# A change to a kernel

A Trainium2 kernel in Tile. Each change is traced through the code before it is run; then its result is given, and at the end why.

## The inputs

From the reference program:

~~~python
kernel_name = 'mk_seq_preln_d1_jaxref_r4_762ed8'
~~~

The reference program's inputs, by name, type and shape:

~~~text
L0_attn_x: float32 [8, 512, 256]
L0_attn_fWin: float32 [256, 1160]
L0_attn_fconvw: float32 [4, 1, 640]
L0_attn_fconvb: float32 [640]
L0_attn_fdtb: float32 [8]
L0_attn_fAlog: float32 [8]
L0_attn_fD: float32 [8]
L0_attn_fnormw: float32 [512]
L0_attn_fWout: float32 [512, 256]
L0_attn_bWin: float32 [256, 1160]
L0_attn_bconvw: float32 [4, 1, 640]
L0_attn_bconvb: float32 [640]
L0_attn_bdtb: float32 [8]
L0_attn_bAlog: float32 [8]
L0_attn_bD: float32 [8]
L0_attn_bnormw: float32 [512]
L0_attn_bWout: float32 [512, 256]
L0_attn_Wo: float32 [512, 256]
L0_attn_bo: float32 [256]
L0_ffn_W: float32 [256, 256]
L0_ffn_b: float32 [256]
L0_ffn_V_r: float32 [256, 32]
L0_ffn_C: float32 [256, 32]
~~~

## The kernel

This version passes the check below. Parts that the changes do not touch are left out, as marked.

~~~python
from contextlib import ExitStack
import concourse.bass as bass
import concourse.tile as tile
from concourse import mybir
from concourse.masks import make_identity
from concourse._compat import with_exitstack
F32 = mybir.dt.float32
AF = mybir.ActivationFunctionType
ALU = mybir.AluOpType
PSUM = bass.MemoryType.PSUM
DRAM = bass.MemoryType.DRAM
P = 128
NB, L, DM = 8, 512, 256
NC = L // P
DI = 512
NS = 64
NH, HD = 8, 64
NK = DM // P
NBLK = DI // P
DPROJ = 2 * DI + 2 * NS + NH
XBC0, DT0 = DI, 2 * DI + 2 * NS
NSG = 2
R = 32
EPS = 1e-5
LOG1P_TERMS = 9
@with_exitstack
def tile_bimamba_ffn(
    ctx: ExitStack,
    tc: tile.TileContext,
    x: bass.AP,
    win: bass.AP,
    conv: bass.AP,
    heads: bass.AP,
    normw: bass.AP,
    wout_t: bass.AP,
    wo: bass.AP,
    bo: bass.AP,
    w_t: bass.AP,
    b_ffn: bass.AP,
    v_t: bass.AP,
    c_t: bass.AP,
# ... lines 42 to 47 stand in the diff
    p_seed = ctx.enter_context(tc.tile_pool(name="p_seed", bufs=1, space=PSUM))
    p_proj = ctx.enter_context(tc.tile_pool(name="p_proj", bufs=3, space=PSUM))
    p_tr = ctx.enter_context(tc.tile_pool(name="p_tr", bufs=2, space=PSUM))
    p_y = ctx.enter_context(tc.tile_pool(name="p_y", bufs=2, space=PSUM))
    xin = ctx.enter_context(tc.tile_pool(name="xin", bufs=2))
    seqp = ctx.enter_context(tc.tile_pool(name="seq", bufs=2))
    small = ctx.enter_context(tc.tile_pool(name="small", bufs=2))
    convp = ctx.enter_context(tc.tile_pool(name="conv", bufs=2))
    chp = ctx.enter_context(tc.tile_pool(name="chunk", bufs=2))
    outp = ctx.enter_context(tc.tile_pool(name="outp", bufs=2))
    def ps(p, shape, name):
        return p.tile(shape, F32, name=name, tag=p.name)
    xt = {}
    def load(b, chunks=1):
        xt[b] = xin.tile([P, NC, DM], F32, name=f"x_{b}", tag="x")
        for c in range(0, NC, NC // chunks):
            cs = slice(c, c + NC // chunks)
            sp.dma_start(out=xt[b][:, cs], in_=x[b].rearrange("(c p) d -> p c d", p=P)[:, cs])
    win_sb = const.tile([P, 2, NK, DT0], F32, name="win_sb")
    wdt = const.tile([P, NK, 184], F32, name="wdt")
    conv_sb = const.tile([P, 2, NBLK + 1, 5], F32, name="conv_sb")
    normw_sb = const.tile([P, 2, NBLK], F32, name="normw_sb")
    bo_sb = const.tile([P, DM], F32, name="bo_sb")
    bf_sb = const.tile([P, DM], F32, name="bf_sb")
    dcol = const.tile([P, 2, NBLK], F32, name="dcol")
    dtb_col = const.tile([P, 1], F32, name="dtb_col")
    a_col = const.tile([P, 1], F32, name="a_col")
    def load_win(d, cols):
        sp.dma_start(out=win_sb[:, d, :, cols], in_=win[d].rearrange("(k p) n -> p k n", p=P)[:, :, cols])
    load(0, NC)
    for d in range(2):
        act.dma_start(out=conv_sb[:, d], in_=conv[d].rearrange("(k p) j -> p k j", p=P))
    load_win(0, slice(XBC0, DT0))
    load(1)
    load_win(1, slice(XBC0, DT0))
    pool.memset(wdt, 0.0)
    for d in range(2):
        act.dma_start(
            out=wdt[:, :, 56 + 64 * d:64 + 64 * d],
            in_=win[d].rearrange("(k p) n -> p k n", p=P)[:, :, DT0:DT0 + NH],
        )
        rows = slice(d * 64, (d + 1) * 64)
        for to, j in ((dtb_col, 0), (a_col, 1)):
            act.dma_start(
                out=to[rows, :], in_=heads[j, d].unsqueeze(0).unsqueeze(2).to_broadcast([NC * NSG, NH, 1])
            )
    for d in range(2):
        load_win(d, slice(0, XBC0))
    for d in range(2):
        sp.dma_start(out=normw_sb[:, d], in_=normw[d].rearrange("(k p) -> p k", p=P))
        for two in range(2):
            sp.dma_start(
                out=dcol[two * HD:(two + 1) * HD, d, :],
                in_=heads[2, d].rearrange("(k two) -> two k", two=2)[two:two + 1, :].to_broadcast([HD, NBLK]),
            )
# ... lines 103 to 110 stand in the diff
    pool.memset(zeros, 0.0)
    neghalf = const.tile([P, NC], F32, name="neghalf")
    pool.memset(neghalf, -0.5)
    samed = const.tile([P, P], F32, name="samed")
    pool.memset(samed, 0.0)
    pool.memset(samed[:64, :64], 1.0)
# ... lines 117 to 124 stand in the diff
        pool.memset(cbd[i], 0.0)
    wy = const.tile([P, 2, NBLK, DM], F32, name="wy")
    wf = const.tile([P, NK, DM], F32, name="wf")
    staged = {}
    def load_weights():
        for d in range(2):
            wot = chp.tile([P, NK, DI], F32, name=f"wot{d}", tag="lam", bufs=6)
            sp.dma_start(out=wot, in_=wout_t[d].rearrange("(k p) n -> p k n", p=P))
            wo_sb = chp.tile([P, NK, DM], F32, name=f"wo_sb{d}", tag="yg", bufs=12)
            sp.dma_start(out=wo_sb, in_=wo[d * DM:(d + 1) * DM].rearrange("(k p) n -> p k n", p=P))
            staged[d] = wot, wo_sb
        wt_sb = chp.tile([P, NK, DM], F32, name="wt_sb", tag="yg", bufs=12)
        sp.dma_start(out=wt_sb, in_=w_t.rearrange("(k p) n -> p k n", p=P))
        vt_sb = outp.tile([R, DM], F32, name="vt_sb", tag="xh2")
        sp.dma_start(out=vt_sb, in_=v_t)
        ct_sb = outp.tile([R, DM], F32, name="ct_sb", tag="xh2")
        sp.dma_start(out=ct_sb, in_=c_t)
        staged["ffn"] = wt_sb, vt_sb, ct_sb
        sp.dma_start(out=bo_sb, in_=bo.to_broadcast([P, DM]))
        sp.dma_start(out=bf_sb, in_=b_ffn.to_broadcast([P, DM]))
    def prepare_wy(d):
        wot, wo_sb = staged[d]
        for blk in range(NBLK):
            pw = ps(p_y, [P, DM], f"pwy_{d}_{blk}")
            for k in range(NK):
                pe.matmul(
                    pw, lhsT=wot[:, k, blk * P:(blk + 1) * P], rhs=wo_sb[:, k, :],
                    start=(k == 0), stop=(k == NK - 1),
                )
            act.activation(wy[:, d, blk, :], pw, AF.Copy, scale=normw_sb[:, d, blk:blk + 1])
    def prepare_wf():
        wt_sb, vt_sb, ct_sb = staged["ffn"]
        for k in range(NK):
# ... lines 158 to 169 stand in the diff
        nm = small.tile([P, n], F32, name=f"{name}_nm", tag=f"lnnm{n}")
        pool.tensor_scalar(rs, mv[:, :, 1], 1.0, EPS, ALU.mult, ALU.add)
        pool.tensor_tensor(rs, rs, neghalf[:, :n], ALU.pow)
        pool.tensor_tensor(nm, mv[:, :, 0], rs, ALU.mult)
# ... lines 174 to 188 stand in the diff
        pt = ps(p_tr, [P, L], f"pxh_{b}_{k}")
        for c in range(NC):
            pe.transpose(pt[:, c * P:(c + 1) * P], xt[b][:, c, k * P:(k + 1) * P], ident)
        act.copy(seq[b]["xhT"][:, k, :], pt)
        if k == NK - 1:
            xt.pop(b)
# ... lines 195 to 249 stand in the diff
        pt = ps(p_tr, [P, 2, P], f"pdw_{b0}")
        pe.transpose(pt[:, 0, :], dt, ident)
        pe.transpose(pt[:, 1, :], wl, ident)
        g["dw"] = sm("dw", b0, (P, 2, P), bufs=2)
        act.copy(g["dw"], pt)
        last = sm("last", b0, (P, 64))
        act.activation(last[F], fold[F], AF.Copy, scale=dec[F, P - 1:P])
        act.activation(last[W], fold[W], AF.Copy, scale=dec[W, 0:1])
        pt = ps(p_tr, [P, NC, NSG * NH], f"ptot_{b0}")
        pe.matmul(pt.rearrange("p c j -> p (c j)"), lhsT=samed, rhs=last, start=True, stop=True)
        g["tot"] = sm("tot", b0, (P, NC, NSG * NH), bufs=2)
        act.copy(g["tot"][F], pt[F])
        act.copy(g["tot"][W], pt[W, ::-1, :])
    class Block:
        def __init__(self, b, d, blk):
            self.b, self.d, self.blk, self.s = b, d, blk, seq[b]
        def project(self):
            b, d, blk, s = self.b, self.d, self.blk, self.s
            if ("xc", d) not in s and blk < NBLK:
                s["xc", d] = seqp.tile([P, NBLK, L], F32, name=f"xc_{b}_{d}", tag="xc", bufs=4)
            c0 = XBC0 + blk * P
            pp = self.pp = ps(p_proj, [P, L], f"pp_{b}_{d}_{blk}")
            for k in range(NK):
                pe.matmul(
                    pp, lhsT=win_sb[:, d, k, c0:c0 + P], rhs=s["xhT"][:, k, :],
                    start=(k == 0), stop=(k == NK - 1),
                )
            if blk == NBLK:
# ... lines 278 to 285 stand in the diff
                if self.d:
                    to, of = of, to
                dve.scalar_tensor_tensor(
                    self.acc[:, to], self.pp[:, of], self.w[:, 3 - j:4 - j], self.acc[:, to],
                    ALU.mult, ALU.add,
                )
        def silu(self):
            b, d, s = self.b, self.d, self.s
            if self.blk < NBLK:
                act.activation(self.acc, self.acc, AF.Silu)
                return
            if "bb" not in s:
                s["bb"] = seqp.tile([P, NC, P], F32, name=f"bb_{b}", tag="bb")
                s["cc"] = seqp.tile([P, NC, P], F32, name=f"cc_{b}", tag="cc")
            bs, cs = slice(0, NS), slice(NS, P)
            for to, rows in ((s["bb"], bs), (cbd[b % 2][:, :, d, :], cs), (s["cc"], cs)):
                half = to[d * NS:(d + 1) * NS]
                act.activation(
                    half if d == 0 else half[:, ::-1, :],
                    self.acc[rows, :].rearrange("p (c t) -> p c t", c=NC), AF.Silu,
                )
    def tokenwise_b(b):
        s = seq[b]
        pt = ps(p_tr, [P, NC, P], f"pbn_{b}")
        for c in range(NC - 1):
            pe.transpose(pt[:, c, :], s["bb"][:, c, :], ident)
        s["bn"] = seqp.tile([P, NC - 1, P], F32, name=f"bn_{b}", tag="bn")
        act.copy(s["bn"], pt[:, :NC - 1, :])
    def hb(ap):
        return ap.rearrange("p (h e) -> p h e", h=NH)
    class Pair:
        def __init__(self, b, c):
            self.b, self.c, self.s = b, c, seq[b]
            self.cn = (c, NC - 1 - c)
            self.tcol = [slice(n * P, (n + 1) * P) for n in self.cn]
            self.name = f"{b}_{c}"
            self.r0 = [d * 64 + (n * NSG + self.s["i"]) * NH for d, n in enumerate(self.cn)]
            self.xdt, self.xw = {}, {}
        def tile(self, tag, shape, bufs=2, d=""):
            return chp.tile(list(shape), F32, name=f"{tag}_{self.name}_{d}", tag=tag, bufs=bufs)
        def fetch(m):
            m.lam = [m.tile("lam", (P, NH, P), 6, d) for d in range(2)]
            for d in range(2):
                sp.dma_start(out=m.lam[d].rearrange("p h t -> p (h t)"), in_=m.spread("dat", d, P))
        def fetch_dec(m):
            if m.c:
                m.dec = m.tile("dec", (P, NH, P))
                for d in range(2):
                    sp.dma_start(
                        out=m.dec[d * NS:(d + 1) * NS].rearrange("p h t -> p (h t)"),
                        in_=m.spread("dec", d, NS),
                    )
        def spread(m, key, d, rows):
            of = m.s["g"][key][m.r0[d]:m.r0[d] + NH, :]
            return of.rearrange("h t -> (h t)").unsqueeze(0).to_broadcast([rows, NH * P])
        def scale_c(m):
            if m.c:
                pool.tensor_tensor(
                    m.dec, m.dec, m.s["cc"][:, m.c, :].unsqueeze(1).to_broadcast([P, NH, P]), ALU.mult
                )
        def scan(m, d):
            for a in range(2):
                lam = m.lam[d].rearrange("p (a h) t -> p a (h t)", a=2)[:, a, :]
                sd = seed
                if d:
                    lam, sd = lam[:, ::-1], seed[:, ::-1]
                dve.tensor_tensor_scan(lam, lam, sd, 0.0, ALU.mult, ALU.add)
        def turn(m, d):
            pt = ps(p_tr, [P, DI], f"pxs_{m.name}_{d}")
            for blk in range(NBLK):
                pe.transpose(pt[:, blk * P:(blk + 1) * P], m.s["xc", d][:, blk, m.tcol[d]], ident)
            m.xw[d] = m.tile("xs", (P, DI), 4, d)
            act.copy(m.xw[d], pt)
        def scale_x(m, d):
            dw = m.s["g"]["dw"]
            cols = slice(m.r0[d], m.r0[d] + NH)
            m.xdt[d] = m.tile("xdt", (P, DI), 4, d)
            for j, to in ((0, m.xdt[d]), (1, m.xw[d])):
                if j == 0 or m.c < NC - 1:
                    pool.tensor_tensor(
                        hb(to), hb(m.xw[d]), dw[:, j, cols].unsqueeze(2).to_broadcast([P, NH, HD]), ALU.mult
                    )
        def cb(m):
            m.pcb = ps(p_tr, [P, 2, P], f"cb_{m.name}")
            pe.matmul(
                m.pcb.rearrange("p d t -> p (d t)"), lhsT=m.s["bb"][:, m.c, :],
                rhs=cbd[m.b % 2][:, m.c].rearrange("p d t -> p (d t)"), start=True, stop=True,
            )
        def mix(m, d):
            dve.tensor_tensor(
                m.lam[d], m.lam[d], m.pcb[:, d, :].unsqueeze(1).to_broadcast([P, NH, P]), ALU.mult
            )
        def skip(m, d):
            yg = m.s["yg", d, m.cn[d]] = m.tile("yg", (P, NBLK, P), 12, d)
            for blk in range(NBLK):
                act.activation(
                    yg[:, blk, :], m.s["xc", d][:, blk, m.tcol[d]], AF.Copy, scale=dcol[:, d, blk:blk + 1]
                )
        def gate(m, d):
            if d == 0:
                m.sz = m.tile("sz", (P, 2, NBLK, P))
            pz = ps(p_proj, [P, NBLK, P], f"pz_{m.name}_{d}")
            for blk in range(NBLK):
                for k in range(NK):
                    pe.matmul(
# ... lines 391 to 397 stand in the diff
                m.h_new = m.tile("h", (P, DI))
                pool.tensor_tensor(
                    hb(m.h_new), hb(m.s["h"]), tot.unsqueeze(2).to_broadcast([P, NH, HD]), ALU.mult
                )
        def outputs(m):
            m.py = [ps(p_y, [P, NBLK, P], f"py_{m.name}_{d}") for d in range(2)]
            def add(d, h, lhsT, rhs, first, last):
                blk, two = divmod(h, 2)
                pe.matmul(
                    m.py[d][two * HD:(two + 1) * HD, blk, :], lhsT=lhsT, rhs=rhs, start=first, stop=last,
                    skip_group_check=True,
                )
            order = [(d, 2 * blk + two) for blk in range(NBLK) for d in range(2) for two in range(2)]
            if m.c:
                for d, h in order:
                    rows = slice(d * NS, (d + 1) * NS)
                    add(d, h, m.s["h"][rows, h * HD:(h + 1) * HD], m.dec[rows, h, :], h < 2, False)
            for d in range(2):
                for h in range(NH):
                    add(d, h, m.xdt[d][:, h * HD:(h + 1) * HD], m.lam[d][:, h, :], m.c == 0 and h < 2, h >= NH - 2)
# ... lines 418 to 424 stand in the diff
            if m.c == 0:
                m.h_new = m.tile("h", (P, DI))
                act.copy(m.h_new, pst)
            else:
                dve.tensor_tensor(m.h_new, m.h_new, pst, ALU.add)
            m.s["h"] = m.h_new
# ... lines 431 to 452 stand in the diff
            self.rows = slice(c * P, (c + 1) * P)
        def load(t):
            t.x1 = outp.tile([P, 1, DM], F32, name=f"x1_{t.name}", tag="x1", bufs=4)
            sp.dma_start(out=t.x1[:, 0, :], in_=x[t.b, t.rows, :])
        def bias1(t):
            pool.tensor_tensor(t.x1[:, 0, :], t.x1[:, 0, :], bo_sb, ALU.add)
        def project(t):
            t.pm = ps(p_proj if t.b == NB - 1 else p_y, [P, 2, DM], f"pm_{t.name}")
            for d in range(2):
                yg = t.s.pop(("yg", d, t.c))
                for blk in range(NBLK):
                    pe.matmul(
                        t.pm[:, d, :], lhsT=yg[:, blk, :], rhs=wy[:, d, blk, :],
                        start=(blk == 0), stop=(blk == NBLK - 1),
                    )
        def residual(t):
            for d in range(2):
# ... lines 470 to 480 stand in the diff
            for k in range(NK):
                pe.transpose(pt[:, k, :], t.xh[:, k * P:(k + 1) * P], ident)
# ... lines 483 to 518 stand in the diff
    pairs = {i: Pair(*order[i]) for i in range(2)}
    for i in range(2):
# ... lines 521 to 540 stand in the diff
            k += m
# ... lines 542 to 560 stand in the diff
        when(begun(i - 2), "store")
        for j in range(n):
# ... lines 563 to 652 stand in the diff
    from concourse.bass_utils import run_bass_kernel_spmd
    g = {k: np.asarray(v) for k, v in inputs.items()}
    def both(name):
        return [g[f"L0_attn_f{name}"], g[f"L0_attn_b{name}"]]
    arrays = {
        "x": g["L0_attn_x"],
        "win": np.stack(both("Win")),
        "conv": np.stack(
            [np.concatenate([w[:, 0, :].T, b[:, None]], axis=1) for w, b in zip(both("convw"), both("convb"))]
        ),
        "heads": np.stack([np.stack(both(n)) for n in ("dtb", "Alog", "D")]),
        "normw": np.stack(both("normw")),
        "wout_t": np.stack([w.T for w in both("Wout")]),
        "wo": g["L0_attn_Wo"],
# ... lines 667 to 674 left out
    args = [
        nc.dram_tensor(k, v.shape, mybir.dt.from_np(v.dtype), kind="ExternalInput").ap()
        for k, v in arrays.items()
    ]
    args.append(nc.dram_tensor("out_0_dram", (NB, L, DM), F32, kind="ExternalOutput").ap())
# ... lines 680 to 683 left out
~~~

## The check

Each version is built for the chip and then run in the instruction-level simulator with its race detector on. The run must end, and the outputs must be finite and agree with the reference within bounds. A version can fail by a data race, a semaphore race, a deadlock, NaN or inf, wrong values, a read of memory that it has not written, or a refusal by the build. The simulator fills memory that was never written with NaN and refuses most reads of bytes that still belong to an earlier tile. Tile gives a tile its slot at its first write; tiles of one tag take their slots in the order in which the code first writes them, while other ready work may be reordered; a deadlock over slots is found when the kernel is built.

## Change 1, to the kernel above

~~~diff
--- before.py
+++ after.py
@@ -42,6 +42,18 @@
     out: bass.AP,
 ):
     nc = tc.nc
+    traced = nc.cur_bb.bb.instructions
+    pinned = {"upto": len(traced)}
+    def pin():
+        for i in traced[pinned["upto"]:]:
+            if i.engine in pinned:
+                tc.add_manual_dep(
+                    i, pinned[i.engine].name,
+                    mybir.DependencyInfo(mybir.DependencyClass.NoSync, mybir.DependencyReason.DATA),
+                    reason="order",
+                )
+            pinned[i.engine] = i
+        pinned["upto"] = len(traced)
     pe, dve, act, pool, sp = nc.tensor, nc.vector, nc.scalar, nc.gpsimd, nc.sync
     const = ctx.enter_context(tc.tile_pool(name="const", bufs=1))
     dram = ctx.enter_context(tc.tile_pool(name="dram", bufs=2, space=DRAM))
@@ -103,8 +115,6 @@
     ident = const.tile([P, P], F32, name="ident")
     make_identity(nc, ident)
     seed = p_seed.tile([P, NC * P], F32, name="seed")
-    for j in range(NC):
-        dve.tensor_copy(seed[:, j * P:(j + 1) * P], ident)
     ones = const.tile([P, 1], F32, name="ones")
     pool.memset(ones, 1.0)
     zeros = const.tile([P, P], F32, name="zeros")
@@ -117,8 +127,6 @@
     pool.memset(samed[64:, 64:], 1.0)
     fold = const.tile([P, 64], F32, name="fold")
     pool.tensor_tensor(fold, ident[:, :64], ident[:, 64:], ALU.add)
-    act.activation(a_col, a_col, AF.Exp)
-    dve.tensor_scalar(a_col, a_col, -1.0, None, ALU.mult)
     cbd = []
     for i in range(2):
         cbd.append(const.tile([P, NC, 2, P], F32, name=f"cbd{i}"))
@@ -158,12 +166,13 @@
             pw = ps(p_y, [P, DM], f"pwf_{k}")
             pe.matmul(pw, lhsT=vt_sb[:, k * P:(k + 1) * P], rhs=ct_sb, start=True, stop=True)
             dve.tensor_tensor(wf[:, k, :], pw, wt_sb[:, k, :], ALU.add)
-    def statistics(src, n, name):
-        st = small.tile([P, n, 6], F32, name=f"{name}_st", tag=f"st{n}")
-        mv = small.tile([P, n, 2], F32, name=f"{name}_mv", tag=f"mv{n}")
-        for c in range(n):
-            dve.bn_stats(st[:, c, :], src[:, c, :])
-            dve.bn_aggr(mv[:, c, :], st[:, c, :])
+    def statistics(src, n, name, only=None, mv=None):
+        if mv is None:
+            mv = small.tile([P, n, 2], F32, name=f"{name}_mv", tag=f"mv{n}")
+        for c in range(n) if only is None else only:
+            st = small.tile([P, 6], F32, name=f"{name}_st{c}", tag="st", bufs=4)
+            dve.bn_stats(st, src[:, c, :])
+            dve.bn_aggr(mv[:, c, :], st)
         return mv
     def scales(mv, n, name):
         rs = small.tile([P, n], F32, name=f"{name}_rs", tag=f"lnrs{n}")
@@ -174,15 +183,16 @@
         pool.tensor_scalar(nm, nm, -1.0, None, ALU.mult)
         return rs, nm
     seq = {b: {} for b in range(NB)}
-    def norm1(b, at_once=NC):
-        xh = xt[b]
-        for c0 in range(0, NC, at_once):
-            name = f"ln1_{b}_{c0}"
-            rs, nm = scales(statistics(xh[:, c0:c0 + at_once], at_once, name), at_once, name)
-            for c in range(at_once):
-                act.activation(
-                    xh[:, c0 + c, :], xh[:, c0 + c, :], AF.Identity, bias=nm[:, c:c + 1], scale=rs[:, c:c + 1]
-                )
+    def stats1(b, c0):
+        seq[b]["mv"] = statistics(xt[b], NC, f"ln1_{b}", range(c0, c0 + 2), seq[b].get("mv"))
+    def scales1(b):
+        seq[b]["rsnm"] = scales(seq[b].pop("mv"), NC, f"ln1_{b}")
+    def norm1(b):
+        rs, nm = seq[b].pop("rsnm")
+        for c in range(NC):
+            act.activation(
+                xt[b][:, c, :], xt[b][:, c, :], AF.Identity, bias=nm[:, c:c + 1], scale=rs[:, c:c + 1]
+            )
     def turn1(b, k):
         if k == 0:
             seq[b]["xhT"] = seqp.tile([P, NK, L], F32, name=f"xhT_{b}", tag="xhT", bufs=3)
@@ -195,55 +205,66 @@
     def sm(name, b0, shape=(P, P), bufs=1):
         return small.tile(list(shape), F32, name=f"{name}_{b0}", tag=name, bufs=bufs)
     F, W = slice(0, 64), slice(64, P)
-    def steps(b0):
-        pd = ps(p_tr, [P, 4, P], f"pdt_{b0}")
-        v, e, z, u = (pd[:, j, :] for j in range(4))
+    def steps_v(b0):
+        pd = ps(p_tr, [P, P], f"pdt_{b0}")
         n = 0
         for i in range(NSG):
             for c in range(NC):
                 w0 = 56 - (c * NSG + i) * NH
                 for k in range(NK):
                     pe.matmul(
-                        v, lhsT=wdt[:, k, w0:w0 + P], rhs=seq[b0 + i]["xhT"][:, k, c * P:(c + 1) * P],
+                        pd, lhsT=wdt[:, k, w0:w0 + P], rhs=seq[b0 + i]["xhT"][:, k, c * P:(c + 1) * P],
                         start=(n == 0), stop=(n == NSG * NC * NK - 1),
                     )
                     n += 1
-        r, dt, dec, wl = (sm(k, b0) for k in ("r", "dt", "dec", "wl"))
-        act.activation(v, v, AF.Identity, bias=dtb_col[:, 0:1])
-        act.activation(e, v, AF.Abs)
-        act.activation(e, e, AF.Exp, scale=-1.0)
-        dve.tensor_scalar(z, e, 2.0, None, ALU.add)
-        dve.reciprocal(r, z)
-        dve.tensor_tensor(z, e, r, ALU.mult)
-        act.activation(u, z, AF.Square)
-        dve.tensor_scalar(v, v, 0.0, None, ALU.max)
-        pol = r
-        dve.tensor_scalar(pol, u, 1.0 / (2 * LOG1P_TERMS - 1), None, ALU.mult)
-        for j in range(LOG1P_TERMS - 2, 0, -1):
-            dve.scalar_tensor_tensor(pol, pol, 1.0 / (2 * j + 1), u, ALU.add, ALU.mult)
-        dve.scalar_tensor_tensor(pol, pol, 1.0, z, ALU.add, ALU.mult)
-        dve.scalar_tensor_tensor(dt, pol, 2.0, v, ALU.mult, ALU.add)
-        pda = u
-        dve.tensor_scalar(pda, dt, a_col[:, 0:1], -1e30, ALU.mult, ALU.max)
-        act.activation(pda, pda, AF.Exp)
-        da = r
-        act.copy(da, pda)
-        dve.tensor_tensor_scan(dec[F], pda[F], zeros[F], 1.0, ALU.mult, ALU.add)
-        dve.tensor_tensor_scan(dec[W, ::-1], pda[W, ::-1], zeros[W], 1.0, ALU.mult, ALU.add)
-        dve.memset(wl[F, P - 1:P], 1.0)
-        dve.memset(wl[W, 0:1], 1.0)
-        dve.tensor_tensor_scan(wl[F, P - 2::-1], pda[F, P - 1:0:-1], zeros[F, 1:], 1.0, ALU.mult, ALU.add)
-        dve.tensor_tensor_scan(wl[W, 1:], pda[W, :P - 1], zeros[W, 1:], 1.0, ALU.mult, ALU.add)
-        pool.tensor_tensor(wl, wl, dt, ALU.mult)
-        dve.memset(da[F, 0:1], 0.0)
-        dve.memset(da[W, P - 1:P], 0.0)
-        g = {"rows": (dt, wl, dec)}
-        g["dat"] = dram.tile([P, P], F32, name=f"dat_{b0}", tag="dat")
-        g["dec"] = dram.tile([P, P], F32, name=f"dec_{b0}", tag="dec")
-        sp.dma_start(out=g["dat"], in_=da)
-        sp.dma_start(out=g["dec"], in_=dec)
-        for i in range(NSG):
-            seq[b0 + i]["g"], seq[b0 + i]["i"] = g, i
+        v = sm("v", b0)
+        act.activation(v, pd, AF.Identity, bias=dtb_col[:, 0:1])
+        return v
+    class Steps:
+        def __init__(self, b0, v):
+            self.b0, self.v = b0, v
+            self.r, self.dt, self.dec, self.wl = (sm(k, b0) for k in ("r", "dt", "dec", "wl"))
+        def begin(m):
+            pzu = ps(p_tr, [P, 2, P], f"pzu_{m.b0}")
+            m.z, m.u = pzu[:, 0, :], pzu[:, 1, :]
+            act.activation(m.u, m.v, AF.Abs)
+            act.activation(m.u, m.u, AF.Exp, scale=-1.0)
+        def ratio(m):
+            dve.tensor_scalar(m.z, m.u, 2.0, None, ALU.add)
+            dve.reciprocal(m.r, m.z)
+            dve.tensor_tensor(m.z, m.u, m.r, ALU.mult)
+            act.activation(m.u, m.z, AF.Square)
+        def series(m):
+            pol, u = m.r, m.u
+            dve.tensor_scalar(pol, u, 1.0 / (2 * LOG1P_TERMS - 1), None, ALU.mult)
+            for j in range(LOG1P_TERMS - 2, 0, -1):
+                dve.scalar_tensor_tensor(pol, pol, 1.0 / (2 * j + 1), u, ALU.add, ALU.mult)
+            dve.scalar_tensor_tensor(pol, pol, 1.0, m.z, ALU.add, ALU.mult)
+            dve.tensor_scalar(u, m.v, 0.0, None, ALU.max)
+            dve.scalar_tensor_tensor(m.dt, pol, 2.0, u, ALU.mult, ALU.add)
+            dve.tensor_scalar(u, m.dt, a_col[:, 0:1], -1e30, ALU.mult, ALU.max)
+            act.activation(u, u, AF.Exp)
+            m.da = m.v
+            act.copy(m.da, u)
+        def decays(m):
+            dec, wl, da, u = m.dec, m.wl, m.da, m.u
+            dve.memset(wl[F, P - 1:P], 1.0)
+            dve.memset(wl[W, 0:1], 1.0)
+            dve.tensor_tensor_scan(wl[F, P - 2::-1], u[F, P - 1:0:-1], zeros[F, 1:], 1.0, ALU.mult, ALU.add)
+            dve.tensor_tensor_scan(wl[W, 1:], u[W, :P - 1], zeros[W, 1:], 1.0, ALU.mult, ALU.add)
+            dve.memset(da[F, 0:1], 0.0)
+            dve.memset(da[W, P - 1:P], 0.0)
+            dve.tensor_tensor_scan(dec[F], u[F], zeros[F], 1.0, ALU.mult, ALU.add)
+            dve.tensor_tensor_scan(dec[W, ::-1], u[W, ::-1], zeros[W], 1.0, ALU.mult, ALU.add)
+            g = {"rows": (m.dt, wl, dec)}
+            g["dat"] = dram.tile([P, P], F32, name=f"dat_{m.b0}", tag="dat")
+            g["dec"] = dram.tile([P, P], F32, name=f"dec_{m.b0}", tag="dec")
+            sp.dma_start(out=g["dat"], in_=da)
+            sp.dma_start(out=g["dec"], in_=dec)
+            for i in range(NSG):
+                seq[m.b0 + i]["g"], seq[m.b0 + i]["i"] = g, i
+        def weigh(m):
+            pool.tensor_tensor(m.wl, m.wl, m.dt, ALU.mult)
     def steps_by_token(b0):
         g = seq[b0]["g"]
         dt, wl, dec = g.pop("rows")
@@ -278,8 +299,9 @@
                 self.acc = convp.tile([P, L], F32, name=f"acc_{b}_{d}", tag="acc")
             else:
                 self.acc = s["xc", d][:, blk, :]
-            w = self.w = conv_sb[:, d, blk, :]
-            act.activation(self.acc, pp, AF.Identity, bias=w[:, 4:5], scale=w[:, 3:4])
+            self.w = conv_sb[:, d, blk, :]
+        def tap(self):
+            act.activation(self.acc, self.pp, AF.Identity, bias=self.w[:, 4:5], scale=self.w[:, 3:4])
         def convolve(self):
             for j in range(1, 4):
                 to, of = slice(j, L), slice(0, L - j)
@@ -391,7 +413,9 @@
                         pz[:, blk, :], lhsT=win_sb[:, d, k, blk * P:(blk + 1) * P],
                         rhs=m.s["xhT"][:, k, m.tcol[d]], start=(k == 0), stop=(k == NK - 1),
                     )
-            act.activation(m.sz[:, d], pz, AF.Silu)
+            m.pz = pz
+        def gate_silu(m, d):
+            act.activation(m.sz[:, d], m.pz, AF.Silu)
         def decay_state(m):
             if 0 < m.c < NC - 1:
                 tot = m.s["g"]["tot"][:, m.c, m.s["i"] * NH:(m.s["i"] + 1) * NH]
@@ -418,7 +442,7 @@
         def add_state(m):
             if m.c == NC - 1:
                 return
-            pst = ps(p_y, [P, DI], f"pst_{m.name}")
+            pst = ps(p_proj, [P, DI], f"pst_{m.name}")
             for d in range(2):
                 rows = slice(d * NS, (d + 1) * NS)
                 pe.matmul(pst[rows, :], lhsT=m.s["bn"][:, m.c, rows], rhs=m.xw[d], start=True, stop=True)
@@ -431,22 +455,26 @@
         def evict(m, d):
             yg = m.s["yg", d, m.cn[d]]
             dve.tensor_tensor(yg, m.py[d], yg, ALU.add)
+        def times_gate(m, d):
+            yg = m.s["yg", d, m.cn[d]]
             pool.tensor_tensor(yg, yg, m.sz[:, d], ALU.mult)
         def square(m, d):
             act.activation(m.sz[:, d], m.s["yg", d, m.cn[d]], AF.Square)
+        def norm_sum(m):
+            m.ss = ps(p_tr, [P, 2], f"ss_{m.name}")
+            for d in range(2):
+                pe.matmul(m.ss[:, d:d + 1], lhsT=m.sz[:, d, 0, :], rhs=ones, start=True, stop=True)
+        def norm_mean(m):
+            m.rs = small.tile([P, 2], F32, name=f"rms_{m.name}", tag="rms", bufs=8)
+            dve.tensor_scalar(m.rs, m.ss, 1.0 / DI, EPS, ALU.mult, ALU.add)
+        def norm_power(m):
+            pool.tensor_tensor(m.rs, m.rs, neghalf[:, :2], ALU.pow)
+            for d in range(2):
+                m.s["rs", d, m.cn[d]] = m.rs[:, d:d + 1]
         def presum(m):
             sq = m.sz
             pool.tensor_tensor(sq[:, :, :2], sq[:, :, :2], sq[:, :, 2:], ALU.add)
             pool.tensor_tensor(sq[:, :, 0], sq[:, :, 0], sq[:, :, 1], ALU.add)
-        def rms(m):
-            ss = ps(p_tr, [P, 2], f"ss_{m.name}")
-            for d in range(2):
-                pe.matmul(ss[:, d:d + 1], lhsT=m.sz[:, d, 0, :], rhs=ones, start=True, stop=True)
-            rs = small.tile([P, 2], F32, name=f"rms_{m.name}", tag="rms", bufs=8)
-            dve.tensor_scalar(rs, ss, 1.0 / DI, EPS, ALU.mult, ALU.add)
-            pool.tensor_tensor(rs, rs, neghalf[:, :2], ALU.pow)
-            for d in range(2):
-                m.s["rs", d, m.cn[d]] = rs[:, d:d + 1]
     class Tail:
         def __init__(self, b, c):
             self.b, self.c, self.s, self.name = b, c, seq[b], f"{b}_{c}"
@@ -470,11 +498,13 @@
                 dve.scalar_tensor_tensor(
                     t.x1[:, 0, :], t.pm[:, d, :], t.s["rs", d, t.c], t.x1[:, 0, :], ALU.mult, ALU.add
                 )
-            mv = statistics(t.x1, 1, f"ln2_{t.name}")
-            t.rs, t.nm = scales(mv, 1, f"ln2_{t.name}")
+            t.mv = statistics(t.x1, 1, f"ln2_{t.name}")
+        def scales(t):
+            t.rs, t.nm = scales(t.mv, 1, f"ln2_{t.name}")
         def norm2(t):
             t.xh = outp.tile([P, DM], F32, name=f"xh2_{t.name}", tag="xh2")
             act.activation(t.xh, t.x1[:, 0, :], AF.Identity, bias=t.nm, scale=t.rs)
+        def bias2(t):
             pool.tensor_tensor(t.x1[:, 0, :], t.x1[:, 0, :], bf_sb, ALU.add)
         def turn(t):
             pt = ps(p_tr, [P, NK, P], f"pxt_{t.name}")
@@ -483,36 +513,75 @@
             t.xT = outp.tile([P, NK, P], F32, name=f"xT_{t.name}", tag="xT")
             act.copy(t.xT, pt)
         def ffn(t):
-            pf = ps(p_y, [P, DM], f"pf_{t.name}")
+            t.pf = ps(p_y, [P, DM], f"pf_{t.name}")
             for k in range(NK):
-                pe.matmul(pf, lhsT=t.xT[:, k, :], rhs=wf[:, k, :], start=(k == 0), stop=(k == NK - 1))
-            dve.tensor_tensor(t.x1[:, 0, :], pf, t.x1[:, 0, :], ALU.add)
+                pe.matmul(t.pf, lhsT=t.xT[:, k, :], rhs=wf[:, k, :], start=(k == 0), stop=(k == NK - 1))
+        def add_ffn(t):
+            dve.tensor_tensor(t.x1[:, 0, :], t.pf, t.x1[:, 0, :], ALU.add)
         def store(t):
             sp.dma_start(out=out[t.b, t.rows, :], in_=t.x1[:, 0, :])
     blocks = [(d, blk) for blk in [NBLK, *range(NBLK)] for d in range(2)]
-    norm1(0, 1)
-    for k in range(NK):
-        turn1(0, k)
     first = {key: Block(0, *key) for key in blocks}
-    def whole(*keys):
-        for key in keys:
-            first[key].project()
-        for key in keys:
-            first[key].convolve()
-        for key in keys:
-            first[key].silu()
-    whole((0, NBLK), (0, 0))
+    xh = xt[0]
+    halves = []
+    for c0 in range(0, NC, 2):
+        mv = statistics(xh[:, c0:c0 + 2], 2, f"ln1_0_{c0}")
+        halves.append(scales(mv, 2, f"ln1_0_{c0}"))
+    for half, (rs, nm) in enumerate(halves):
+        c = 2 * half
+        act.activation(xh[:, c, :], xh[:, c, :], AF.Identity, bias=nm[:, 0:1], scale=rs[:, 0:1])
+        c += 1
+        dve.tensor_scalar(xh[:, c, :], xh[:, c, :], rs[:, 1:2], nm[:, 1:2], ALU.mult, ALU.add)
+    seq[0]["xhT"] = seqp.tile([P, NK, L], F32, name="xhT_0", tag="xhT", bufs=3)
+    pt = [ps(p_tr, [P, L], f"pxh_0_{k}") for k in range(NK)]
+    for c in range(NC):
+        for k in range(NK):
+            pe.transpose(pt[k][:, c * P:(c + 1) * P], xh[:, c, k * P:(k + 1) * P], ident)
+    act.copy(seq[0]["xhT"][:, 0, :], pt[0])
+    dve.tensor_copy(seq[0]["xhT"][:, 1, :], pt[1])
+    xt.pop(0)
+    for j in range(NC):
+        dve.tensor_copy(seed[:, j * P:(j + 1) * P], ident)
+    def projected(*key):
+        first[key].project()
+        first[key].tap()
+    projected(0, NBLK)
+    projected(0, 0)
+    projected(0, 1)
+    stats1(1, 0)
+    first[0, NBLK].convolve()
+    stats1(1, 2)
+    scales1(1)
     norm1(1)
     for k in range(NK):
         turn1(1, k)
-    steps(0)
-    whole((1, NBLK), (0, 1))
-    whole((1, 0), (1, 1))
+    first[0, NBLK].silu()
+    v = steps_v(0)
+    st = Steps(0, v)
+    st.begin()
+    act.activation(a_col, a_col, AF.Exp)
+    first[0, 0].convolve()
+    dve.tensor_scalar(a_col, a_col, -1.0, None, ALU.mult)
+    st.ratio()
+    first[0, 0].silu()
+    projected(1, NBLK)
+    first[0, 1].convolve()
+    st.series()
+    first[0, 1].silu()
+    projected(1, 0)
+    first[1, NBLK].convolve()
+    st.decays()
+    st.weigh()
+    first[1, NBLK].silu()
+    projected(1, 1)
     load_weights()
+    first[1, 0].convolve()
+    tokenwise_b(0)
     steps_by_token(0)
-    whole((0, 2), (1, 2))
-    tokenwise_b(0)
-    whole((0, 3), (1, 3))
+    first[1, 0].silu()
+    projected(0, 2)
+    first[1, 1].convolve()
+    first[1, 1].silu()
     load(2)
     order = [(b, c) for b in range(NB) for c in range(NC)]
     n = len(order)
@@ -521,20 +590,44 @@
         pairs[i].fetch()
         pairs[i].fetch_dec()
     q = pairs[0]
-    for d in range(2):
-        q.scan(d)
-        q.turn(d)
-        q.scale_x(d)
+    projected(1, 2)
+    first[0, 2].convolve()
+    first[0, 2].silu()
+    projected(0, 3)
+    first[1, 2].convolve()
+    first[1, 2].silu()
+    projected(1, 3)
+    q.scan(0)
+    first[0, 3].convolve()
+    first[0, 3].silu()
+    q.turn(0)
+    q.scale_x(0)
+    first[1, 3].convolve()
+    q.skip(0)
+    first[1, 3].silu()
+    q.gate(0)
+    q.gate_silu(0)
+    q.turn(1)
+    q.scale_x(1)
+    q.gate(1)
+    q.gate_silu(1)
     q.cb()
-    for d in range(2):
-        q.mix(d)
-        q.skip(d)
-        q.gate(d)
+    q.skip(1)
+    q.mix(0)
+    q.scan(1)
+    q.mix(1)
+    prepare_wy(0)
+    prepare_wy(1)
+    prepare_wf()
+    pin()
     todo = {}
     for b in range(1, NB):
-        share = ((b - 1, 0, 4), (b - 1, 1, 3), (b - 1, 2, 3))
-        if b > 1:
-            share = ((b - 2, 3, 2), (b - 1, 0, 3), (b - 1, 1, 3), (b - 1, 2, 2))
+        if b == 1:
+            share = ((0, 0, 4), (0, 1, 3), (0, 2, 3))
+        elif b % NSG:
+            share = ((b - 2, 3, 3), (b - 1, 0, 3), (b - 1, 1, 2), (b - 1, 2, 2))
+        else:
+            share = ((b - 2, 3, 3), (b - 1, 0, 1), (b - 1, 1, 3), (b - 1, 2, 3))
         k = 0
         for bb, c, m in share:
             todo[bb, c] = [Block(b, *blocks[k + j]) for j in range(m)]
@@ -542,19 +635,22 @@
     ends = [(b, c) for b in range(NB) for c in (1, 2, 0, 3)]
     begin = [min(j + NC - 1, n - 1 + (j % NC) // 2) if j >= n - NC else j + NC - 1 for j in range(n)]
     tails = {}
-    nothing = None
-    def when(t, what):
+    def when(t, *what):
         for one in t if isinstance(t, list) else [t]:
             if one is not None:
-                getattr(one, what)()
+                for w in what:
+                    getattr(one, w)()
     def begun(at):
         return [tails[j] for j in range(n) if begin[j] == at]
+    st = late = before = None
     for i in range(n + 3):
         p, q = pairs.get(i), pairs.get(i + 1)
         b, c = order[i] if i < n else (NB, 0)
         t, t0 = begun(i), begun(i - 1)
         work = todo.get((b, c), [])
         work = work + [None] * (4 - len(work))
+        even = b % NSG == 0
+        ahead = b + 2 if even else b + 1
         if i + 2 < n:
             pairs[i + 2] = Pair(*order[i + 2])
             pairs[i + 2].fetch()
@@ -563,90 +659,101 @@
             if begin[j] == i + 1:
                 tails[j] = Tail(*ends[j])
                 tails[j].load()
-        if c == 2 and b + 3 < NB:
+        if even and c == 0 and b + 3 < NB:
             load(b + 3)
-        if q:
-            q.scan(0)
+        if not even and c == 1 and b + 3 < NB:
+            load(b + 3)
+        when(t0, "scales", "norm2", "bias2")
+        when(before, "norm_power")
         if p:
             p.decay_state()
-        if q:
-            q.scale_c()
-        when(t, "bias1")
+        when(late, "silu")
         if p:
             p.outputs()
-        when(t0, "norm2")
+            for d in range(2):
+                p.evict(d)
+                p.times_gate(d)
+            p.add_state()
+        if q:
+            for d in range(2):
+                q.turn(d)
         when(work[0], "project")
         if p:
             for d in range(2):
-                p.evict(d)
-            if i + 2 < n:
-                pairs[i + 2].fetch_dec()
-            p.add_state()
+                p.square(d)
+        when(work[0], "tap")
+        when(t0, "turn")
         if q:
-            for d in range(2):
-                q.turn(d)
-        if p:
-            for d in range(2):
-                p.square(d)
+            q.cb()
+            q.gate(0)
+            q.gate_silu(0)
+            for d in range(2):
+                q.scale_x(d)
+        if st and c == 0:
+            st.begin()
+            st.ratio()
         if q:
-            q.scan(1)
-            for d in range(2):
-                q.scale_x(d)
-            q.cb()
-        when(work[0], "convolve")
+            for d in range(2):
+                q.scan(d)
+            q.skip(0)
+        when(work[0], "convolve", "silu")
+        if q:
+            q.mix(0)
+            q.mix(1)
+        if st and c == 0:
+            st.series()
+            st.decays()
+            st.weigh()
+        when(t0, "ffn", "add_ffn")
+        when(t, "bias1")
         if p:
             p.presum()
         if q:
-            q.skip(0)
-        when(t, "project")
+            q.scale_c()
+        when(t, "project", "residual")
+        if even and 1 <= c <= 2 and ahead + 1 < NB:
+            stats1(ahead + 1, 2 * c - 2)
+        if even and c == 0 and ahead < NB:
+            stats1(ahead, 2)
+            if b == 0:
+                stats1(ahead, 0)
+            scales1(ahead)
+        if not even and c == 3 and b + 3 < NB:
+            stats1(b + 3, 0)
+        if even and c == 2 and ahead + 1 < NB:
+            scales1(ahead + 1)
+        when(work[1], "project", "tap")
         if q:
-            q.mix(0)
-        when(work[0], "silu")
-        when(work[1], "project")
-        if q:
-            q.gate(0)
+            q.skip(1)
         when(work[1], "convolve")
         if q:
-            q.skip(1)
-        when(work[2], "project")
-        if q:
-            q.mix(1)
+            q.gate(1)
+            q.gate_silu(1)
         when(work[1], "silu")
-        when(t, "residual")
-        when(t0, "turn")
-        if q:
-            q.gate(1)
-        when(work[2], "convolve")
-        when(work[2], "silu")
-        when(work[3], "project")
-        when(t0, "ffn")
         if p:
-            p.rms()
-        when(work[3], "convolve")
-        when(work[3], "silu")
+            p.norm_sum()
+            p.norm_mean()
+        if c == 0 and b + 1 < NB:
+            tokenwise_b(b + 1)
+        for w in work[2:]:
+            when(w, "project", "tap", "convolve")
+        if b == 0:
+            when(work[3], "silu")
+        late, before = work[2], p
+        if i + 2 < n:
+            pairs[i + 2].fetch_dec()
+        if even and c in (1, 3) and ahead < NB:
+            one = ahead + (c == 3)
+            norm1(one)
+            turn1(one, 0)
+            turn1(one, 1)
+            if c == 3:
+                st = Steps(ahead, steps_v(ahead))
+        if not even and c == 1 and st:
+            steps_by_token(ahead)
+            st = None
         pairs.pop(i, None)
-        if b == 0 and c < 2:
-            prepare_wy(c)
-        if b == 0 and c == 2:
-            prepare_wf()
-        if b + 1 < NB:
-            if c == 0:
-                tokenwise_b(b + 1)
-            if b % NSG == 0 and b + 2 < NB:
-                if c == 1:
-                    norm1(b + 2)
-                if c == 2:
-                    turn1(b + 2, 0)
-                    turn1(b + 2, 1)
-                if c == 3:
-                    norm1(b + 3)
-            if b % NSG == 1:
-                if c == 0:
-                    turn1(b + 2, 0)
-                    turn1(b + 2, 1)
-                    steps(b + 1)
-                if c == 1:
-                    steps_by_token(b + 1)
+        pin()
 def kernel(**inputs):
     import numpy as np
     import concourse.bacc as bacc
~~~

### Trace

**Step 1: the hunks in order.**
- `pin()` takes every instruction traced since the last call and adds an edge from it to the previous one on the same engine.
- Seed copies and `a_col` preparation move later.
- `statistics` uses `[P, 6]` tiles, tag `st`, 4 slots. `norm1` splits into `stats1`, `scales1`, `norm1`.
- `steps` becomes `steps_v` (one `p_tr` bank, then SBUF `v`) and `Steps` (`pzu`, one `p_tr` bank).
- `tap`, `gate_silu`, `times_gate`, `norm_sum/mean/power`, `bias2`, `add_ffn` are split off. `pst` moves from `p_y` to `p_proj`.
- The prologue is rewritten, `prepare_wy/wf` move into it, and `pin()` follows. `share` changes; the main loop is reordered and ends each trip with `pin()`.

**Step 2: what `pin()` fixes.** `pinned["upto"]` starts at the length of the list at kernel entry, so the prologue is covered too. For each instruction, `tc.add_manual_dep(i, pinned[i.engine].name, ...)` makes `i` follow the previous instruction of its engine. No engine is exempt, so the DMAs issued by `sp` form one chain in code order. Hence every slot wait must now be satisfied by releases whose last access is not behind the waiting instruction in that chain. Each tag must be tested for this, since the original could let other ready work go first.

**Step 3: `p_tr`, 2 banks.** Does `pzu` block anything? In the prologue, `pdt_0` is read out by the activation into `v`, then `pzu_0` lives from `begin` to `decays`. Between them nothing else takes a `p_tr` bank: `projected(1, NBLK)`, `projected(1, 0)` and the convolutions use `p_proj`. In the loop at c=0, `cb` and `pzu` are both live until `mix(1)` and `decays`, with scan, skip, convolve and silu between. Two banks suffice.

**Step 4: `p_proj`, 3 banks, and `p_y`, 2.** The first three `projected` calls fill `p_proj`; `first[0, NBLK].convolve()` precedes the fourth, `(0, 0)` is convolved before the fifth, `(0, 1)` before the sixth. In the loop, `pst` is consumed inside `add_state`; the block 0 bank and `pz` are two at once. `py` takes both `p_y` banks and `evict` empties both before `ffn` or `pm`. In code order every release comes first.

**Step 5: the steps data.** Is `g` set before it is used? For b=2, `steps_v(2)` runs at (0,3) after `turn1(3, 1)`. `decays` runs at (1,0), `steps_by_token(2)` at (1,1), and `Pair(2, 0)` is created at (1,2). The `da` written by `act.copy(m.da, u)` overwrites `v` only after `dve.tensor_scalar(u, m.v, 0.0, ...)` has read it. Each of the instructions there takes at most one PSUM tensor, for example `m.z` with `m.u` in `tensor_scalar`, where `m.u` alone is the input. `ratio` multiplies PSUM `m.u` by SBUF `m.r`. These reads are supplied.

**Step 6: statistics and `x`, 2 slots.** At (0,0) `load(3)` takes the slot of `x_1`, transposed in the prologue. `stats1(2, 2)` and `stats1(2, 0)` fill all four columns before `scales1(2)`. At (0,1) and (0,2) sequence 3 gets its halves. At (1,1) `load(4)` follows `turn1(2, 1)` at (0,1). At (1,3) `stats1(4, 0)` and at (2,0) `stats1(4, 2)` complete the columns. No column is read unwritten.

**Step 7: `lam`, `yg`, `xhT`.** `wot` holds two of six `lam` slots and the two prologue fetches hold four; `prepare_wy` releases two before `pairs[2].fetch()`. At `skip(0)` in trip i, 2i+3 gate tiles have been taken and 2(i-3) released, leaving 9 of 12. `xhT_3` is written at (0,3), after the last gate of sequence 0 at trip 2. These three close within code order.

**Step 8: `rms` and the late silu.** `norm_power` of pair i-1 runs at the start of trip i. Tails 30 and 31 need pair 31; `before` at trip 32 is pair 31, ahead of `residual`. `late` silus `work[2]` one trip on, before anything reads it; only `b == 0` has a `work[3]`, and its silu is called.

**Step 9: `x1`, 4 slots.** The first write is the DMA in `Tail.load`, on `sp`; the last read is `store`, also on `sp`. With n=32, `begin[j] = j + 3` up to j=27, so tail 26 begins at 29 and tail 27 at 30. The last four give min(31, 31)=31, min(32, 31)=31, min(33, 32)=32, min(34, 32)=32.
- First trips: a load at trip i stands beside begun(i-1) and begun(i), so 3 live.
- Trip 30: `when(begun(i - 2), "store")` stores tail 25; loads 28 and 29 join 26 and 27, making 4.
- Trip 31: the store covers begun(29) = {26}. Tails 27, 28, 29 remain, and loads of 30 and 31 follow, making 5 against `bufs=4`.

**Step 10: can the fifth load be served?** The load of tail 31 needs one of tails 27, 28, 29, 30 released. Tail 27 is begun(30); its `store` is emitted at trip 32 by `begun(i - 2)`. Tails 28 and 29 are stored at trip 33, tail 30 at trip 34. All four stores are `sp.dma_start`, emitted after the load of 31, and the second-to-last `pin()` calls chain them behind it. Without the chain, the store of tail 27 could be issued before that load, since it depends only on its own `add_ffn`. With it, store 27 waits for load 31 in the `sp` order and load 31 waits for the slot that store 27 frees. `add_ffn` of tail 27 itself stands at trip 31 and does not help, since the store is still a reader of the tile.

**Step 11: remaining tail tags.** Two tails per trip use `xh2`, `xT`, `mv1` and `lnrs1` with two slots each. `scales` for `t0` precedes `residual` for `t`, which bounds `mv1`, and `xh2`, `xT` and `lnrs1` are each last read in the trip that takes them, so none of these goes past two.

**Step 12: weighing.** The numerics, PSUM banks and data flow hold up. The one count that exceeds its slots is `x1` at trip 31: five live tiles in four slots, with every releasing store chained behind the load that waits. That holds on every schedule the edges permit, so a deadlock found during the build is the forecast. The doubt left is whether `traced` is the live list, on which the edges depend.

Verdict before the run: it deadlocks (chance of passing: 7 in 100).

### Result

The version deadlocked.

~~~text
DeadlockException: Deadlock detected!
Tile x1_7_3_6178 (needed by I-6179, InstDMACopy from kernel.py::484) is waiting for a slot of tag 'x1' of pool 'outp' (bufs=4); all of that tag's slots are held by x1_6_3_5871, x1_7_0_6176, x1_7_1_6025, x1_7_2_6027.
If the tiles on a line above must be live at the same time, raise bufs= for their tag or give some of them another tag.
  line 787, in kernel: with tile.TileContext(nc) as tc:
~~~

## Trying a fix

Steps 9 and 10 found it: x1_7_3 is tail 31, and x1_6_3, x1_7_1, x1_7_2 and x1_7_0 are tails 27 to 30. Loading in a tail's own trip puts store 27 ahead of load 31 without a fifth slot.

~~~diff
--- before.py
+++ after.py
@@ -659,5 +659,5 @@
             if begin[j] == i + 1:
                 tails[j] = Tail(*ends[j])
-                tails[j].load()
+        when(t, "load")
         if even and c == 0 and b + 3 < NB:
             load(b + 3)
~~~

Each load now stands after the stores of begun(i - 2) and before bias1 in the same trip. Trip 31 holds tails 27, 28 and 29; trip 32 stores 27, then holds 28 to 31, exactly four. Tails are still built one trip early, so begun finds them. No memory is added and pin() stays. The remaining risk is a different fault in the last trips or a race that the build failure hid. Chance of passing: 86 in 100.

The patched version passed the check.

The run confirms that every slot wait of the build can now be met and that the outputs agree with the reference; it was not run on a chip. The patch cures the fault for the check and leaves `pin()` whole. It gives up overlap: every tail's load, not only those of the last trips, comes one trip later, in the trip of its `bias1`. Another place is `bufs=5` for tag `x1`, which costs 1 KiB more per partition; no run tested it.

## Why change 1 failed

The deciding rule comes from the code: under `pin()`, an `sp` instruction may wait for a slot that an `sp` store frees only if that store stands before it in code order.

The early store and load lines stood in the earlier passing kernel too, with the same `begin` and `bufs=4`. What protected them there was the absence of `pin()`: a store that was ready could be ordered before the load that waited for its slot.

On a chip. The build stops while the instructions are being ordered, so no program exists and nothing reaches a chip.

The trace in hindsight. Steps 9 and 10 decided it: step 9 made the count, and step 10 showed that the chain closes the cycle.

Step 10 has one slip: "the second-to-last `pin()` calls". With `range(n + 3)` the trips end at 34, and the edges that put the store of tail 27 behind the load of tail 31 are completed by the call ending trip 32, the third from last. The finding is unaffected.

The open doubt of step 12, whether `traced` is the live list, is very likely settled: without the edges the ready store of tail 27 could have gone first. The passing run of the patched version also bears out step 12's view that the numerics, PSUM banks and data flow hold up.

To carry over. When a change pins each engine's instructions to code order, recount every tag's live tiles in that order, including the last trips where a `min(...)` bunches the schedule, and check that each freeing store stands before the load that needs its slot on the same queue.
